# A change to a kernel

A Trainium2 kernel in Tile. Each change is traced through the code before it is run; then its result is given, and at the end why.

## The inputs

From the reference program:

~~~python
kernel_name = 'mk_decoder_preln_d1_seqx_r4_2e1123'
~~~

The reference program's inputs, by name, type and shape:

~~~text
x: float32 [32, 112, 256]
ctx_1024: float32 [32, 375, 256]
mask_BxSxS2_ik1: int32 [32, 112, 375]
L0_attn_norm1_w: float32 [256]
L0_attn_Wq: float32 [256, 256]
L0_attn_Wk: float32 [256, 256]
L0_attn_Wv: float32 [256, 256]
L0_attn_beta_w: float32 [256, 1]
L0_attn_beta_b: float32 [1]
L0_attn_Wo: float32 [256, 256]
L0_attn_alpha_logit: float32 [256]
L0_attn_norm2_w: float32 [256]
L0_attn_w_gate: float32 [256, 512]
L0_attn_w_up: float32 [256, 512]
L0_attn_w_down: float32 [512, 256]
L0_xattn_wq: float32 [256, 256]
L0_xattn_wk: float32 [256, 256]
L0_xattn_wv: float32 [256, 256]
L0_xattn_w_out: float32 [256, 256]
L0_ffn_gate_w: float32 [6, 256]
L0_ffn_gate_b: float32 [6]
L0_ffn_ew1: float32 [6, 256, 256]
L0_ffn_ew2: float32 [6, 256, 256]
L0_ffn_ew3: float32 [6, 256, 256]
L0_ffn_fc1: float32 [256, 256]
L0_ffn_fc2: float32 [256, 256]
L0_ffn_fc3: float32 [256, 256]
~~~

## The kernel

This version passes the check below. Parts that the changes do not touch are left out, as marked.

~~~python
from contextlib import ExitStack
import concourse.bass as bass
import concourse.tile as tile
from concourse import mybir
from concourse.masks import make_identity
from concourse._compat import with_exitstack
F32 = mybir.dt.float32
I32 = mybir.dt.int32
U32 = mybir.dt.uint32
AF = mybir.ActivationFunctionType
ALU = mybir.AluOpType
AX = mybir.AxisListType
PSUM = bass.MemoryType.PSUM
P = 128
GB = 4
NEG = -1.0e9
BIG = 3.0e38
@with_exitstack
def tile_decoder(ctx: ExitStack, tc: tile.TileContext, t: dict, out: bass.AP):
    nc = tc.nc
    x, ctxT, mask = t["x"], t["ctxT"], t["mask"]
    B, T, D = x.shape
    SK = ctxT.shape[2]
    H, HD = 16, 16
    NE = t["gate_wT"].shape[1]
    HID = t["w_gate"].shape[1]
    NC = D // P
    NT = GB * T
    KC = 3
    KP = SK // KC
    groups = B // GB
    SB = (groups - 1) * GB
    TM = P
    NTM = (2 * SB * T + NE * (TM - 1)) // TM
    NL = (SB * T + TM - 1) // TM
    CAP = NL * TM
    const = ctx.enter_context(tc.tile_pool(name="const", bufs=1))
    io = ctx.enter_context(tc.tile_pool(name="io", bufs=2))
    tok = ctx.enter_context(tc.tile_pool(name="tok", bufs=1))
    feat = ctx.enter_context(tc.tile_pool(name="feat", bufs=1))
    att = ctx.enter_context(tc.tile_pool(name="att", bufs=2))
    moe = ctx.enter_context(tc.tile_pool(name="moe", bufs=2))
    small = ctx.enter_context(tc.tile_pool(name="small", bufs=2))
    ps = ctx.enter_context(tc.tile_pool(name="ps", bufs=8, space=PSUM))
    dram = ctx.enter_context(tc.tile_pool(name="dram", bufs=1, space=bass.MemoryType.DRAM))
    early = ExitStack()
    dlt = early.enter_context(tc.tile_pool(name="dlt", bufs=1))
    lists = [dram.tile([NE * CAP, 1], F32, name=f"lists_{i}") for i in range(2 * GB)]
    rows = dram.tile([SB * T, D], F32, name="rows")
    results = dram.tile([2 * SB * T + NTM * TM, D], F32, name="results")
    kept = [dram.tile([GB, T, D], F32, name=f"kept_{g}") for g in range(groups - 1)]
    ctx.enter_context(tc.manual_schedule(engines={mybir.EngineType.PE}))
    spent = [0.0]
    def matmul(dst, lhsT, rhs, start=True, stop=True):
        n = 1
        for k in dst.shape[1:]:
            n *= k
        spent[0] += 2 * max(0.125, 0.017 + n / 1200)
        nc.tensor.matmul(dst, lhsT, rhs, start=start, stop=stop)
    def transpose(dst, src, one):
        spent[0] += 0.13
        nc.tensor.transpose(dst, src, one)
    def bank(name):
        return ps.tile([P, 512], F32, tag="bank", name=name)
    def load_x(g):
        xt = io.tile([T, GB, D], F32, tag="x", name=f"x_{g}", bufs=3)
        for b in range(1 if g else GB):
            some = slice(0, GB) if g else slice(b, b + 1)
            nc.sync.dma_start(out=xt[:, some], in_=x[g * GB : (g + 1) * GB][some].rearrange("b t d -> t b d"))
        return xt
    def load_ctx(b):
        cT = io.tile([P, NC, SK], F32, tag="cT", name=f"cT_{b}")
        nc.sync.dma_start(out=cT, in_=ctxT[b].rearrange("(c p) k -> p c k", p=P))
        mk = io.tile([T, SK], I32, tag="mk", name=f"mk_{b}")
        nc.sync.dma_start(out=mk, in_=mask[b])
        return cT, mk
    def weight(key):
        w = t[key]
        k, n = w.shape
        sb = const.tile([P, k // P, n], F32, tag=key, name=f"w_{key}")
        nc.sync.dma_start(out=sb, in_=w.rearrange("(c p) n -> p c n", p=P))
        return sb
    def expert_weights(e):
        for key, sb in (("ew1T", ew13[:, e, :, 0]), ("ew3T", ew13[:, e, :, 1]), ("ew2T", ew2[:, e])):
            nc.sync.dma_start(out=sb, in_=t[key][e].rearrange("(c p) n -> p c n", p=P))
    def per_feature(key):
        sb = const.tile([P, NC], F32, tag=key, name=f"v_{key}")
        nc.sync.dma_start(out=sb, in_=t[key].rearrange("(c p) -> p c", p=P))
        return sb
    x_next = load_x(0)
    n1 = per_feature("norm1_w")
    al = per_feature("alpha_logit")
    nbb = const.tile([T, 1], F32, tag="nbb", name="nbb")
    nc.sync.dma_start(out=nbb, in_=t["beta_b"].partition_broadcast(T))
    wk, wq, wv = weight("Wk"), weight("Wq"), weight("Wv")
    nwb = const.tile([T, D], F32, tag="nwb", name="nwb")
    wb = tok.tile([T, D], F32, tag="h", name="wb", bufs=3)
    nc.sync.dma_start(out=nwb, in_=t["beta_w"].rearrange("d o -> (d o)").partition_broadcast(T))
    nc.sync.dma_start(out=wb, in_=t["norm1_w"].partition_broadcast(T))
    nc.gpsimd.tensor_tensor(nwb, nwb, wb, ALU.mult)
    ctx_first = load_ctx(0)
    xwk, xwv = weight("xwkT"), weight("xwvT")
    n2 = per_feature("norm2_w")
    wo = weight("Wo")
    w_gate, w_up, w_down = weight("w_gate"), weight("w_up"), weight("w_down")
    xwq, xwo = weight("xwqT"), weight("xwoT")
    ctx_second = load_ctx(1)
    x_second = load_x(1)
    gb = const.tile([T, NE], F32, tag="gb", name="gb")
    nc.sync.dma_start(out=gb, in_=t["gate_b"].partition_broadcast(T))
    w_route = weight("gate_wT")
    fc1, fc2, fc3 = weight("fc1T"), weight("fc2T"), weight("fc3T")
    MI = t["ew1T"].shape[2]
    ident = const.tile([P, P], F32, tag="ident", name="ident")
    make_identity(nc, ident)
    causal = const.tile([T, T], F32, tag="causal", name="causal")
    nc.gpsimd.memset(causal, 1.0)
    nc.gpsimd.affine_select(
        out=causal, in_=causal, pattern=[[1, T]], compare_op=ALU.is_ge, fill=0.0, base=0, channel_multiplier=-1
    )
    sub = const.tile([P, P], F32, tag="sub", name="sub")
    nc.gpsimd.memset(sub, 0.0)
    first = sub.rearrange("p (n h) -> p n h", h=2)[:, :, 0]
    nc.gpsimd.affine_select(
        out=first, in_=first, pattern=[[-2, P // 2]], compare_op=ALU.not_equal, fill=1.0, base=-1, channel_multiplier=1
    )
    levels = []
    s = 2
    while s < T:
        n = P // (2 * s)
        lv = const.tile([P, P], F32, tag=f"lv{s}", name=f"lv{s}")
# ... lines 132 to 144 left out
    before = const.tile([T, NE, NE], F32, tag="before", name="before")
# ... lines 146 to 150 left out
    earlier = const.tile([T, T], F32, tag="earlier", name="earlier")
    nc.vector.tensor_tensor(earlier, causal, ident[:T, :T], ALU.subtract)
    ones = const.tile([T, P], F32, tag="ones", name="ones")
    nc.vector.memset(ones, 1.0)
    zeros = att.tile([TM, NE * NL], F32, tag="neg", name="zeros")
# ... lines 156 to 158 left out
    number = const.tile([T, 2, SB], F32, tag="number", name="number")
# ... lines 160 to 162 left out
    head = const.tile([P, NE], F32, tag="head", name="head")
    nc.gpsimd.iota(head, pattern=[[CAP, NE]], base=0, channel_multiplier=0, allow_small_or_imprecise_dtypes=True)
    free = const.tile([P, NE], F32, tag="free", name="free")
    nc.vector.tensor_copy(free, head)
    row_f = const.tile([T, 2, SB], F32, tag="row_f", name="row_f")
    row_i = const.tile([T, 2, SB], U32, tag="row_i", name="row_i")
    gate = const.tile([T, 2, SB], F32, tag="gate", name="gate")
    qscale = const.tile([P, 2], F32, tag="qscale", name="qscale")
    nc.vector.tensor_reduce(
        out=qscale, in_=ident.rearrange("p (j r k) -> p r j k", r=2, k=HD), axis=AX.XY, op=ALU.add
    )
    nc.vector.tensor_scalar_mul(qscale, qscale, 1.0 / HD**0.5)
    vxs = [const.tile([KP, KC, H // 2, 3, HD], F32, tag=f"vx{i}", name=f"vx{i}") for i in range(2)]
    for vx in vxs:
        nc.gpsimd.memset(vx[:, :, :, 1, :], 0.0)
    alpha = const.tile([P, NC], F32, tag="alpha", name="alpha")
    keep = const.tile([P, NC], F32, tag="keep", name="keep")
    nc.scalar.activation(alpha, al, AF.Exp, scale=-1.0)
    nc.vector.tensor_scalar_add(alpha, alpha, 1.0)
    nc.vector.reciprocal(alpha, alpha)
    nc.vector.tensor_scalar(keep, alpha, -1.0, 1.0, ALU.mult, ALU.add)
    nc.vector.tensor_scalar_mul(nbb, nbb, -1.0)
    def stat(tag, n=GB):
        return small.tile([T, n], F32, tag=tag, name=tag)
    def rsqrt_of(dst, v):
        n = v.shape[1]
        guess = stat("rs_i", n)
        nc.vector.tensor_scalar(guess.bitcast(I32), v.bitcast(I32), 1, None, ALU.logical_shift_right)
        nc.vector.tensor_scalar(guess.bitcast(I32), guess.bitcast(I32), -1.0, float(0x5F3759DF), ALU.mult, ALU.add)
        y, u = guess, stat("rs_u", n)
        for i in range(3):
            nc.vector.tensor_tensor(u, y, y, ALU.mult)
            nc.vector.scalar_tensor_tensor(u, u, -0.5, v, ALU.mult, ALU.mult)
            to = dst if i == 2 else guess
            nc.vector.scalar_tensor_tensor(to, u, 1.5, y, ALU.add, ALU.mult)
    def layernorm(dst, src, rms=None):
        st = small.tile([T, GB, 6], F32, tag="bst", name="bst")
        mv = small.tile([T, GB, 2], F32, tag="bmv", name="bmv")
        for b in range(GB):
            nc.vector.bn_stats(out=st[:, b, :], in_=src[:, b, :])
            nc.vector.bn_aggr(out=mv[:, b, :], in_=st[:, b, :])
        both = stat("both", 2 * GB)
        nc.vector.tensor_scalar_add(both[:, :GB], mv[:, :, 1], 1e-5)
        n = GB
        if rms is not None:
            nc.vector.scalar_tensor_tensor(both[:, GB:], both[:, :GB], 1e-6, mv[:, :, 1], ALU.mult, ALU.add)
            n = 2 * GB
        r = stat("rstd", 2 * GB)
        rsqrt_of(r[:, :n], both[:, :n])
        for b in range(GB):
            nc.vector.tensor_scalar(
                dst[:, b, :], src[:, b, :], mv[:, b, 0:1], r[:, b : b + 1], ALU.subtract, ALU.mult
            )
        if rms is not None:
            off = stat("off")
            nc.vector.scalar_tensor_tensor(off, mv[:, :, 0], -1.0, r[:, GB:], ALU.mult, ALU.mult)
            for b in range(GB):
                nc.scalar.activation(
                    rms[:, b, :], src[:, b, :], AF.Identity, bias=off[:, b : b + 1], scale=r[:, GB + b : GB + b + 1]
                )
    def to_features(src, scale=None):
        dst = feat.tile([P, NC, NT], F32, tag="nT", name="nT", bufs=3)
        for c in range(NC):
            pt = bank("pt")
            for b in range(GB):
                transpose(pt[:, b * T : (b + 1) * T], src[:, b, c * P : (c + 1) * P], ident[:T, :T])
            if c % 2 == 0:
                if scale is None:
                    nc.vector.tensor_copy(dst[:, c, :], pt[:, :NT])
                else:
                    nc.vector.tensor_scalar_mul(dst[:, c, :], pt[:, :NT], scale[:, c : c + 1])
            elif scale is None:
                nc.scalar.copy(dst[:, c, :], pt[:, :NT])
            else:
                nc.scalar.activation(dst[:, c, :], pt[:, :NT], AF.Copy, scale=scale[:, c : c + 1])
        return dst
    def project(dst, w, m, src):
        for c in range(NC):
            matmul(dst, w[:, c, m * P : (m + 1) * P], src[:, c, :], start=(c == 0), stop=(c == NC - 1))
    def back(dst, srcT, w, b):
        n = w.shape[1]
        for c in range(n):
            matmul(dst, srcT[:, c, b * T : (b + 1) * T], w[:, c, :], start=(c == 0), stop=(c == n - 1))
    def bcast(v, n):
        return v.unsqueeze(2).to_broadcast([v.shape[0], v.shape[1], n])
    def over_batches(m):
        return m.unsqueeze(1).to_broadcast([m.shape[0], GB, m.shape[1]])
    def delta_block(g, xt):
        a = dlt.tile([T, GB, D], F32, tag="a", name=f"a_{g}")
        h = tok.tile([T, GB, D], F32, tag="h", name=f"h_{g}", bufs=3)
        layernorm(a, xt, h)
        plain = nc.vector if g == 0 else nc.gpsimd
        hb = dlt.tile([T, GB, D], F32, tag="u", name=f"hb_{g}")
        plain.tensor_tensor(hb, h, over_batches(nwb), ALU.mult)
        beta = stat("beta")
        nc.vector.tensor_reduce(out=beta, in_=hb, axis=AX.X, op=ALU.add)
        nc.scalar.activation(beta, beta, AF.Exp, bias=nbb, scale=-1.0)
        nc.vector.tensor_scalar_add(beta, beta, 1.0)
        nc.vector.reciprocal(beta, beta)
        yield
        hT = to_features(h, n1)
        yield
        qk = dlt.tile([P, 2 * NC, NT], F32, tag="qk", name=f"qk_{g}")
        qT, kT = qk[:, :NC], qk[:, NC:]
        vE = dlt.tile([P, NC, NT], F32, tag="vo", name=f"vE_{g}")
# ... lines 268 to 277 left out
        for m in range(NC):
            pv = bank("pv")
            project(pv[:, :NT], wv, m, hT)
            vs = dlt.tile([P, NT], F32, tag="vs", name=f"vs_{g}_{m}")
# ... lines 282 to 288 left out
        G = dlt.tile([T, GB, T], F32, tag="G", name=f"G_{g}")
        A = dlt.tile([T, GB, T], F32, tag="A", name=f"A_{g}")
# ... lines 291 to 306 left out
            )
        sq = dlt.tile([T, GB, T], F32, tag="C", name=f"sq_{g}", bufs=2)
        plain.tensor_tensor(sq, G, over_batches(ident[:T, :T]), ALU.mult)
        ss = stat("ss")
        nc.vector.tensor_reduce(out=ss, in_=sq, axis=AX.X, op=ALU.add)
        nc.vector.tensor_scalar_max(ss, ss, 1e-24)
        br2 = stat("br2")
        nc.vector.reciprocal(br2, ss)
        nc.vector.tensor_tensor(br2, br2, beta, ALU.mult)
        br = stat("br")
        rsqrt_of(br, ss)
        nc.vector.tensor_tensor(br, br, beta, ALU.mult)
        X = dlt.tile([T, GB, T], F32, tag="X", name=f"X_{g}")
        W = dlt.tile([T, GB, T], F32, tag="W", name=f"W_{g}", bufs=2)
        plain.tensor_tensor(W, G, over_batches(sub[:T, :T]), ALU.mult)
        plain.tensor_tensor(W, W, bcast(br2, T), ALU.mult)
        plain.tensor_tensor(X, over_batches(ident[:T, :T]), W, ALU.subtract)
        yield
        yield
        def between_halves(i):
            C = dlt.tile([T, GB, T], F32, tag="C", name=f"C_{g}_{i}", bufs=2)
            nc.gpsimd.tensor_tensor(C, G, over_batches(levels[i][:T, :T]), ALU.mult)
            return C
        C = between_halves(0)
        for i in range(len(levels)):
            pw = bank("pw")
            for b in range(GB):
                matmul(pw[:T, b * T : (b + 1) * T], C[:, b, :], X[:, b, :], start=True, stop=True)
            W = dlt.tile([T, GB, T], F32, tag="W", name=f"W_{g}_{i}", bufs=2)
            nc.vector.tensor_tensor(W, pw[:T, :NT].rearrange("p (b t) -> p b t", b=GB), bcast(br2, T), ALU.mult)
# ... lines 337 to 339 left out
            Y = dlt.tile([T, GB, T], F32, tag="Y", name=f"Y_{g}_{i}")
            nc.scalar.copy(Y.rearrange("p b t -> p (b t)"), py[:T, :NT])
            yield
            if i < len(levels) - 1:
                px = bank("px")
                for b in range(GB):
                    matmul(px[:T, b * T : (b + 1) * T], Y[:, b, :], W[:, b, :], start=True, stop=True)
                Xf = X.rearrange("p b t -> p (b t)")
                nc.vector.tensor_tensor(Xf, Xf, px[:T, :NT], ALU.subtract)
                C = between_halves(i + 1)
# ... lines 350 to 356 left out
        V = tok.tile([T, GB, D], F32, tag="h", name=f"V_{g}", bufs=3)
        U = dlt.tile([T, GB, D], F32, tag="u", name=f"U_{g}")
# ... lines 359 to 378 left out
        oT = dlt.tile([P, NC, NT], F32, tag="vo", name=f"oT_{g}")
# ... lines 380 to 387 left out
        x1 = dlt.tile([T, GB, D], F32, tag="u", name=f"x1_{g}")
        for b2 in range(GB // 2):
# ... lines 390 to 393 left out
            nc.vector.tensor_tensor(
                x1[:, two, :], a[:, two, :], pw[:T].rearrange("p (b d) -> p b d", b=2), ALU.add
            )
        h2 = tok.tile([T, GB, D], F32, tag="h", name=f"h2_{g}", bufs=3)
        r2 = stat("r2")
        for b in range(GB):
            nc.scalar.activation(
                h2[:, b, :], x1[:, b, :], AF.Square, scale=1.0 / D**0.5, accum_out=r2[:, b : b + 1]
            )
        ms = stat("ms")
        nc.vector.tensor_scalar_add(ms, r2, 1e-6)
        rsqrt_of(r2, ms)
        for b in range(GB):
            nc.scalar.activation(h2[:, b, :], x1[:, b, :], AF.Copy, scale=r2[:, b : b + 1])
        yield
        yield
        yield
        h2T = to_features(h2, n2)
        yield
        gT = dlt.tile([P, HID // P, NT], F32, tag="qk", name=f"gT_{g}")
        for m in range(HID // P):
            gated(gT[:, m, :], w_gate, w_up, m, h2T)
            yield
        nc.gpsimd.tensor_tensor(xt, xt, x1, ALU.add)
        for b2 in range(GB // 2):
            pd = bank("pd")
            for i in range(2):
                back(pd[:T, i * D : (i + 1) * D], gT, w_down, 2 * b2 + i)
            two = slice(2 * b2, 2 * b2 + 2)
            nc.vector.tensor_tensor(
                xt[:, two, :], xt[:, two, :], pd[:T].rearrange("p (b d) -> p b d", b=2), ALU.add
            )
            yield
    def silu(dst, v):
        nc.scalar.activation(dst, v, AF.Tanh, scale=0.5)
        nc.vector.scalar_tensor_tensor(dst, dst, 1.0, v, ALU.add, ALU.mult)
    def gated(dst, w1, w3, m, aT):
        p1, p3 = bank("pg1"), bank("pg3")
        project(p1[:, :NT], w1, m, aT)
        project(p3[:, :NT], w3, m, aT)
        silu(dst, p1[:, :NT])
        nc.vector.scalar_tensor_tensor(dst, dst, 0.5, p3[:, :NT], ALU.mult, ALU.mult)
    def queries(g, xt):
        a2 = tok.tile([T, GB, D], F32, tag="h", name=f"a2_{g}", bufs=3)
        layernorm(a2, xt)
        yield
        yield
        aT = to_features(a2)
        yield
        qz_of[g] = qz = feat.tile([P, 2, NC, NT], F32, tag="qz", name=f"qz_{g}", bufs=2)
        for m in range(NC):
            pq = bank("pxq")
            project(pq[:, :NT], xwq, m, aT)
            nc.vector.tensor_scalar_mul(qz[:, 0, m, :], pq[:, :NT], qscale[:, 0:1])
            nc.scalar.activation(qz[:, 1, m, :], pq[:, :NT], AF.Copy, scale=qscale[:, 1:2])
        yield
    def keys_values(b):
        cT, mk = ctx_of.pop(b)
        neg = att.tile([T, SK], F32, tag="neg", name=f"neg_{b}")
        first = nc.vector.tensor_scalar(neg, mk, 1.0, NEG, ALU.is_equal, ALU.mult)
        if b < 2:
            tc.keep_in_program_order(first)
        flip = small.tile([T, 1], F32, tag="flip", name=f"flip_{b}")
        nc.vector.tensor_reduce(out=flip, in_=neg, axis=AX.X, op=ALU.max)
        nc.vector.tensor_scalar(flip, flip, -1.0, -1.0, ALU.is_gt, ALU.mult)
        kx = att.tile([P, NC, SK], F32, tag="kx", name=f"kx_{b}")
        vx = vxs[b % 2]
        kv_of[b] = (neg, flip), kx, vx
        for m in range(NC):
            pk = bank("pxk")
            project(pk[:, :SK], xwk, m, cT)
            nc.scalar.copy(kx[:, m, :], pk[:, :SK])
            yield
        for kc in range(KC):
            pv = bank("pxv")
            for c in range(NC):
                matmul(
                    pv[:KP, :D], cT[:, c, kc * KP : (kc + 1) * KP], xwv[:, c, :], start=(c == 0), stop=(c == NC - 1)
                )
            nc.vector.tensor_copy(
                vx[:, kc, :, 0::2, :], pv[:KP, :D].rearrange("p (h r d) -> p h r d", r=2, d=HD)
            )
            yield
    def scores(n):
        b, m, r = quads[n]
        if b not in sums_of:
            sums_of[b] = small.tile([T, H], F32, tag="sums", name=f"sums_{b}")
        (neg, flip), kx, _ = kv_of[b]
        qz = qz_of[b // GB]
        cols = slice((b % GB) * T, (b % GB + 1) * T)
        e = att.tile([T, 4, SK], F32, tag="e", name=f"e_{b}_{m}{r}", bufs=3)
        nmx = small.tile([T, 4], F32, tag="nmx", name="nmx")
        four = [bank("psc") for _ in range(4)]
        for j in range(4):
            rows = slice(32 * j, 32 * j + 32)
            nc.tensor.matmul(four[j][:T, :SK], qz[rows, r, m, cols], kx[rows, m, :], start=True, stop=True)
        for j in range(4):
            hd = 8 * m + 2 * j + r
            nc.vector.tensor_tensor_reduce(
                e[:, j, :], four[j][:T, :SK], neg, flip, BIG, ALU.add, ALU.min, nmx[:, j : j + 1]
            )
            nc.scalar.activation(
                e[:, j, :], e[:, j, :], AF.Exp, scale=-1.0, bias=nmx[:, j : j + 1],
                accum_out=sums_of[b][:, hd : hd + 1],
            )
        e_of[n] = e
    def turned(n):
        b, m, r = quads[n]
        e = e_of.pop(n)
        eT_of[n] = eT = att.tile([KP, KC, 4, T], F32, tag="eT", name=f"eT_{b}_{m}{r}")
        for kc in range(KC):
            pt = bank("pet")
            for j in range(4):
                nc.tensor.transpose(pt[:KP, j * T : (j + 1) * T], e[:, j, kc * KP : (kc + 1) * KP], ident[:T, :T])
            dst = eT[:, kc].rearrange("p j t -> p (j t)")
            nc.scalar.copy(dst, pt[:KP, :NT])
    def product(n):
        b, m, r = quads[n]
        eT, vx = eT_of.pop(n), kv_of[b][2]
        if b not in po_of:
            po = bank(f"po_{b}")
            po_of[b] = po[:, : NC * T].rearrange("p (m t) -> p m t", m=NC)
        for kc in range(KC):
            for j in range(4):
                pair_of = vx[:, kc, 4 * m + j].rearrange("p h d -> p (h d)")
                nc.tensor.matmul(
                    po_of[b][32 * j : 32 * j + 32, m, :],
                    pair_of[:, HD * r : HD * r + 32],
                    eT[:, kc, j, :],
                    start=(r == 0 and kc == 0),
                    stop=(r == 1 and kc == KC - 1),
                )
    def cross_out(b):
        xt, i = x_of[b // GB], b % GB
        rs = small.tile([T, H], F32, tag="rs", name="rs")
        nc.vector.reciprocal(rs, sums_of.pop(b))
        wide = io.tile([T, H, HD], F32, tag="mk", name=f"wide_{b}")
        nc.vector.tensor_copy(wide, bcast(rs, HD))
        of = wide.rearrange("p h d -> p (h d)")
        yield
        pt = bank("pot")
        for c in range(NC):
            transpose(pt[:, c * T : (c + 1) * T], of[:, c * P : (c + 1) * P], ident[:T, :T])
        rT = att.tile([P, NC, T], F32, tag="oTx", name=f"oTx_{b}", bufs=1)
        nc.scalar.copy(rT.rearrange("p c t -> p (c t)"), pt[:, : NC * T])
        nc.vector.tensor_tensor(rT, po_of.pop(b), rT, ALU.mult)
        yield
        pw = bank("pxo")
        back(pw[:T, :D], rT, xwo, 0)
        nc.vector.tensor_tensor(xt[:, i, :], xt[:, i, :], pw[:T, :D], ALU.add)
        yield
    def route(g, aT):
        pr = bank("pr")
        for b in range(GB):
            back(pr[:T, b * NE : (b + 1) * NE], aT, w_route, b)
        prob = small.tile([T, GB, NE], F32, tag="prob", name=f"prob_{g}")
        nc.vector.tensor_tensor(
            prob, pr[:T, : GB * NE].rearrange("p (b e) -> p b e", b=GB), over_batches(gb), ALU.add
        )
        nc.scalar.activation(prob, prob, AF.Exp, scale=-1.0)
        nc.vector.tensor_scalar_add(prob, prob, 1.0)
        nc.vector.reciprocal(prob, prob)
        shape = [T, GB, NE, NE]
        others = prob.unsqueeze(2).to_broadcast(shape)
        own = prob.unsqueeze(3).to_broadcast(shape)
        above = small.tile(shape, F32, tag="above", name=f"above_{g}", bufs=1)
        same = small.tile(shape, F32, tag="same", name=f"same_{g}", bufs=1)
        nc.vector.tensor_tensor(above, others, own, ALU.is_gt)
        nc.vector.tensor_tensor(same, others, own, ALU.is_equal)
        nc.vector.tensor_tensor(same, same, before.unsqueeze(1).to_broadcast(shape), ALU.mult)
        nc.vector.tensor_tensor(above, above, same, ALU.add)
        place = small.tile([T, GB, NE], F32, tag="place", name=f"place_{g}")
        nc.vector.tensor_reduce(out=place, in_=above, axis=AX.X, op=ALU.add)
        ge = small.tile([T, GB, NE], F32, tag="ge", name=f"ge_{g}")
        nc.vector.scalar_tensor_tensor(ge, place, 1.5, prob, ALU.is_lt, ALU.mult)
        ws = stat("ws")
        nc.vector.tensor_reduce(out=ws, in_=ge, axis=AX.X, op=ALU.add)
        nc.vector.tensor_scalar_add(ws, ws, 1e-8)
        nc.vector.reciprocal(ws, ws)
        nc.vector.tensor_tensor(ge, ge, bcast(ws, NE), ALU.mult)
        return place, ge
    def dispatch(g, a3, place, ge):
# ... lines 576 to 579 left out
        pick = small.tile([T, 2, GB, NE], F32, tag="pick", name=f"pick_{g}", bufs=1)
        work = small.tile([T, 2, GB, NE], F32, tag="work", name=f"work_{g}", bufs=1)
        taken = small.tile([T, GB, NE], F32, tag="taken", name=f"taken_{g}", bufs=1)
# ... lines 583 to 593 left out
        rank = small.tile([T, GB, NE], F32, tag="rank", name=f"rank_{g}", bufs=1)
# ... lines 595 to 608 left out
    def ffn(g, e, aT, w1, w3, w2, emit):
        n = w2.shape[1]
        hT = moe.tile([P, n, NT], F32, tag="hT", name=f"hT_{g}_{e}")
        for m in range(n):
            gated(hT[:, m, :], w1, w3, m, aT)
            yield
        for b2 in range(GB // 2):
            pd = bank("pe2")
            for i in range(2):
                back(pd[:T, i * D : (i + 1) * D], hT, w2, 2 * b2 + i)
            emit(b2, pd)
            yield
    def shared(g, acc, aT, first=lambda: None):
        def emit(b2, pd):
            two = slice(2 * b2, 2 * b2 + 2)
            nc.vector.tensor_tensor(
                acc[:, two, :], acc[:, two, :], pd[:T].rearrange("p (b d) -> p b d", b=2), ALU.add
            )
        for i, _ in enumerate(ffn(g, NE, aT, fc1, fc2, fc3, emit)):
            yield
            if i == 0:
                first()
                yield
    def store(g, acc):
        nc.sync.dma_start(out=out[g * GB : (g + 1) * GB].rearrange("b t d -> t b d"), in_=acc)
    def normed(g, acc):
        a3 = tok.tile([T, GB, D], F32, tag="h", name=f"a3_{g}", bufs=3)
        layernorm(a3, acc)
        return a3
    def mixture_sparse(g, acc):
        a3 = normed(g, acc)
        yield
        aT = to_features(a3)
        yield
        places = dispatch(g, a3, *route(g, aT))
        next(places)
        yield
        yield from shared(g, acc, aT, lambda: next(places, None))
        nc.sync.dma_start(out=kept[g].rearrange("b t d -> t b d"), in_=acc)
    def mixture_dense(g, acc):
        a3 = normed(g, acc)
        yield
        aT = to_features(a3)
        _, ge = route(g, aT)
        for e in range(NE):
            def emit(b2, pd):
                for i in range(2):
                    b = 2 * b2 + i
                    nc.vector.scalar_tensor_tensor(
                        acc[:, b, :], pd[:T, i * D : (i + 1) * D], ge[:, b, e : e + 1], acc[:, b, :],
                        ALU.mult, ALU.add,
                    )
            yield from ffn(g, e, aT, ew13[:, e, :, 0], ew13[:, e, :, 1], ew2[:, e], emit)
        yield from shared(g, acc, aT)
    def tables():
        def tab(name, shape, dt=F32):
            return late.tile(shape, dt, tag=name, name=name)
        gathers = []
        at = tab("at", [1, NTM])
        nc.gpsimd.iota(at, pattern=[[1, NTM]], base=0, channel_multiplier=0, allow_small_or_imprecise_dtypes=True)
        line = tab("line", [NTM, 1])
        nc.gpsimd.iota(line, pattern=[[0, 1]], base=0, channel_multiplier=1, allow_small_or_imprecise_dtypes=True)
# ... lines 671 to 674 left out
        more = att.tile([P, NE, NL], F32, tag="e", name="more", bufs=3)
# ... lines 676 to 678 left out
        tiles = tab("tiles", [P, NE])
# ... lines 680 to 698 left out
        over = att.tile(shape, F32, tag="e", name="over", bufs=3)
# ... lines 700 to 708 left out
        for i, table in enumerate(lists):
            part = late.tile([NTM, TM], F32, tag=("xg", "xg", "xg", "xg", "xT", "xT", "hs", "hs")[i],
# ... lines 711 to 742 left out
        for _ in range(4):
# ... lines 744 to 746 left out
    def gather(i, take):
        xg = late.tile([TM, D], F32, tag="xg", name=f"xg_{i}", bufs=4)
        nc.gpsimd.indirect_dma_start(
            out=xg, out_offset=None, in_=rows[:],
            in_offset=bass.IndirectOffsetOnAxis(ap=take[:, i : i + 1], axis=0),
        )
        return xg
    def sparse_tiles(take, put, which, xgs):
        w13 = ew13.rearrange("p e c j n -> p (e c j n)")
        w2 = ew2.rearrange("p e c n -> p (e c n)")
        CH = MI // P
        xTs, hs, hTs, at, scatters = {}, {}, {}, {}, []
        def turn(src, tag, pool, name, n, on_act):
            pt = bank(name)
            for c in range(n):
                transpose(pt[:, c * TM : (c + 1) * TM], src[:, c * P : (c + 1) * P], ident)
            dst = pool.tile([P, n, TM], F32, tag=tag, name=name, bufs=2)
            if on_act:
                nc.scalar.copy(dst.rearrange("p c t -> p (c t)"), pt[:, : n * TM])
            else:
                nc.vector.tensor_copy(dst.rearrange("p c t -> p (c t)"), pt[:, : n * TM])
            return dst
        def up(i):
# ... lines 770 to 779 left out
            h = late.tile([TM, MI], F32, tag="hs", name=f"hs_{i}", bufs=3)
# ... lines 781 to 783 left out
        def down(i):
# ... lines 785 to 790 left out
            y = late.tile([TM, D], F32, tag="y", name=f"y_{i}", bufs=3)
# ... lines 792 to 811 left out
    def combine():
        homes = [(io, "x", 3), (att, "e", 3), (att, "eT", 2), (feat, "qz", 2)] * 2 + [(tok, "h", 3)]
        def ask(g):
            three = []
            for i in range(3):
                pool, tag, bufs = homes[(3 * g + i) % len(homes)]
                h = pool.tile([T, GB, D], F32, tag=tag, name=f"back_{g}_{i}", bufs=bufs)
                if i == 0:
                    src = kept[g].rearrange("b t d -> t b d")
                else:
                    at = ((i - 1) * SB + g * GB) * T
                    src = results[at : at + GB * T].rearrange("(b t) d -> t b d", t=T)
                nc.sync.dma_start(out=h, in_=src)
                three.append(h)
            return three
        asked = [ask(0), ask(1)]
        for g in range(groups - 1):
            if g + 2 < groups - 1:
                asked.append(ask(g + 2))
            xk, *ys = asked[g]
            yield
            for b in range(GB):
                i = g * GB + b
                for c in range(2):
                    nc.vector.scalar_tensor_tensor(
                        xk[:, b], ys[c][:, b], gate[:, c, i : i + 1], xk[:, b], ALU.mult, ALU.add
                    )
                yield
            store(g, xk)
    quads = [(b, m, r) for b in range(B) for m in range(NC) for r in range(2)]
    per = len(quads) // groups
    each = per // GB
    x_of, ctx_of = {0: x_next, 1: x_second}, {0: ctx_first, 1: ctx_second}
    qz_of, kv_of, sums_of, e_of, eT_of, po_of = {}, {}, {}, {}, {}, {}
    def chained(*parts):
        for part in parts:
            yield from part
    def drain(stream):
        for _ in stream:
            pass
    costs = []
    def metered(stream):
        before = spent[0]
        for _ in stream:
            costs.append(spent[0] - before)
            yield
            before = spent[0]
    def ahead(g):
        yield from delta_block(g, x_of[g])
        yield from queries(g, x_of[g])
    early_kv = chained(keys_values(0), keys_values(1))
    for i, _ in enumerate(metered(ahead(0))):
        for _ in range({5: 2, 8: 1, 10: 1, 12: 1, 14: 1, 16: 1, 22: 2, 33: 1}.get(i, 0)):
            next(early_kv, None)
    drain(early_kv)
    def loads():
        for e in range(NE):
            expert_weights(e)
            yield
    idle = [cost < 0.3 for cost in costs]
    costs = [max(cost, 1.4) for cost in costs]
    four_out, mixed = 4 * 5 * 1.1, 9 * 1.7
    main, others, out_of, kv = ahead(1), iter(()), iter(()), iter(())
    at = 0
    for n in range(len(quads) + 2):
        g, i = divmod(n, per)
        b, q = divmod(n, each)
        last = g >= groups - 1
        if i == 0:
            gone = 0.0
        if i == 0 and 0 < g < groups:
            drain(main)
            others = mixture_sparse(g - 1, x_of[g - 1])
            if g < groups - 1:
                main, at = following, 1
            else:
                early.close()
                late = ctx.enter_context(tc.tile_pool(name="late", bufs=1))
                ew13 = late.tile([P, NE, NC, 2, MI], F32, tag="ew13", name="ew13")
                ew2 = late.tile([P, NE, MI // P, D], F32, tag="ew2", name="ew2")
                tiles = tables()
                main = loads()
        side, mains, pauses = [], [], 0
        if q == 1:
            if b + 2 < B:
                ctx_of[b + 2] = load_ctx(b + 2)
            if b + 1 < B and b + 1 not in kv_of:
                kv = keys_values(b + 1)
        if b > 0:
            side += [kv] * (0, 2, 2, 1)[q]
        if last:
            mains.append(main)
            side += [others] * ((0, 0, 0, 1, 1, 1, 2, 1, 1, 1, 1, 0, 0, 0, 0, 0)[i] if g < groups else 0)
            side += [tiles] * ((0, 0, 0, 0, 0, 0, 0, 1, 1, 1, 0, 1, 4, 4, 4, 4)[i] if g < groups else 3)
        else:
            if g > 0 and i in (3, 4, 5, 7, 8, 9, 10, 11, 12):
                side.append(others)
            if i == 13 and g + 2 < groups:
                x_of[g + 2] = load_x(g + 2)
                following = ahead(g + 2)
            whole = sum(costs) + (four_out + mixed if g else 0.75 * four_out)
            want = whole * (i + 1) / per - sum(1.1 if x is kv else 1.7 for x in side) - gone
            gone += sum(1.1 if x is kv else 1.7 for x in side)
            while at < len(costs) and len(mains) < 3 and (want > costs[at] / 2 or not mains):
                if idle[at]:
                    pauses += 1
                mains.append(main)
                want -= costs[at]
                gone += costs[at]
                at += 1
        if q == 1 and b > 0:
            out_of = cross_out(b - 1)
            next(out_of)
        if n > 1:
            turned(n - 2)
        def filler(first):
            for pile in (first, mains if first is side else side):
                if pile:
                    next(pile.pop(0), None)
                    return
        asked, until = n >= len(quads), spent[0]
        if mains and (pauses or last):
            next(mains.pop(0), None)
            filler(side)
        else:
            filler(mains)
        if spent[0] == until and not asked:
            scores(n)
            asked = True
        if n > 1:
            product(n - 2)
        filler(side if len(side) >= len(mains) else mains)
        if not asked:
            scores(n)
        if q == 2:
            drain(out_of)
        while mains or side:
            for pile in (side, mains):
                if pile:
                    next(pile.pop(0), None)
        if q == 1:
            next(out_of, None)
        if i == per - 1 and g + 2 < groups:
            drain(main)
            next(following)
    for _ in range(2):
        next(tiles)
    drain(out_of)
    dense = mixture_dense(groups - 1, x_of[groups - 1])
    next(dense)
    drain(tiles)
    rest = combine()
    next(rest)
    for _ in dense:
        next(rest, None)
    store(groups - 1, x_of[groups - 1])
    drain(rest)
def _layout(inputs):
    import numpy as np
    a = {k: np.asarray(v) for k, v in inputs.items()}
    swap = lambda v: np.ascontiguousarray(np.swapaxes(v, -1, -2))
    return {
        "x": a["x"],
        "ctxT": swap(a["ctx_1024"]),
# ... lines 976 to 1001 left out
def kernel(**inputs):
# ... lines 1003 to 1007 left out
    for name, v in _layout(inputs).items():
        v = np.ascontiguousarray(v)
        arrays[f"in_{name}_dram"] = v
        args[name] = nc.dram_tensor(f"in_{name}_dram", v.shape, mybir.dt.from_np(v.dtype), kind="ExternalInput").ap()
    out = nc.dram_tensor("out_0_dram", args["x"].shape, F32, kind="ExternalOutput").ap()
# ... lines 1013 to 1017 left out
~~~

## The check

Each version is built for the chip and then run in the instruction-level simulator with its race detector on. The run must end, and the outputs must be finite and agree with the reference within bounds. A version can fail by a data race, a semaphore race, a deadlock, NaN or inf, wrong values, a read of memory that it has not written, or a refusal by the build. The simulator fills memory that was never written with NaN and refuses most reads of bytes that still belong to an earlier tile. Tile gives a tile its slot at its first write; tiles of one tag take their slots in the order in which the code first writes them, while other ready work may be reordered; a deadlock over slots is found when the kernel is built.

## Change 1, to the kernel above

~~~diff
--- before.py
+++ after.py
@@ -68,12 +68,16 @@
             some = slice(0, GB) if g else slice(b, b + 1)
             nc.sync.dma_start(out=xt[:, some], in_=x[g * GB : (g + 1) * GB][some].rearrange("b t d -> t b d"))
         return xt
-    def load_ctx(b):
+    def load_keys(b):
         cT = io.tile([P, NC, SK], F32, tag="cT", name=f"cT_{b}")
         nc.sync.dma_start(out=cT, in_=ctxT[b].rearrange("(c p) k -> p c k", p=P))
+        return cT
+    def load_mask(b):
         mk = io.tile([T, SK], I32, tag="mk", name=f"mk_{b}")
         nc.sync.dma_start(out=mk, in_=mask[b])
-        return cT, mk
+        return mk
+    def load_ctx(b):
+        return load_keys(b), load_mask(b)
     def weight(key):
         w = t[key]
         k, n = w.shape
@@ -92,19 +96,21 @@
     al = per_feature("alpha_logit")
     nbb = const.tile([T, 1], F32, tag="nbb", name="nbb")
     nc.sync.dma_start(out=nbb, in_=t["beta_b"].partition_broadcast(T))
+    xwk = weight("xwkT")
+    ctx_first = load_keys(0)
+    xwv = weight("xwvT")
     wk, wq, wv = weight("Wk"), weight("Wq"), weight("Wv")
     nwb = const.tile([T, D], F32, tag="nwb", name="nwb")
     wb = tok.tile([T, D], F32, tag="h", name="wb", bufs=3)
     nc.sync.dma_start(out=nwb, in_=t["beta_w"].rearrange("d o -> (d o)").partition_broadcast(T))
     nc.sync.dma_start(out=wb, in_=t["norm1_w"].partition_broadcast(T))
     nc.gpsimd.tensor_tensor(nwb, nwb, wb, ALU.mult)
-    ctx_first = load_ctx(0)
-    xwk, xwv = weight("xwkT"), weight("xwvT")
+    ctx_first = ctx_first, load_mask(0)
+    ctx_second = load_ctx(1)
     n2 = per_feature("norm2_w")
     wo = weight("Wo")
     w_gate, w_up, w_down = weight("w_gate"), weight("w_up"), weight("w_down")
     xwq, xwo = weight("xwqT"), weight("xwoT")
-    ctx_second = load_ctx(1)
     x_second = load_x(1)
     gb = const.tile([T, NE], F32, tag="gb", name="gb")
     nc.sync.dma_start(out=gb, in_=t["gate_b"].partition_broadcast(T))
@@ -182,6 +188,7 @@
     nc.vector.reciprocal(alpha, alpha)
     nc.vector.tensor_scalar(keep, alpha, -1.0, 1.0, ALU.mult, ALU.add)
     nc.vector.tensor_scalar_mul(nbb, nbb, -1.0)
+    ctx.enter_context(tc.manual_schedule(engines={mybir.EngineType.DVE, mybir.EngineType.Activation}))
     def stat(tag, n=GB):
         return small.tile([T, n], F32, tag=tag, name=tag)
     def rsqrt_of(dst, v):
@@ -201,6 +208,8 @@
         for b in range(GB):
             nc.vector.bn_stats(out=st[:, b, :], in_=src[:, b, :])
             nc.vector.bn_aggr(out=mv[:, b, :], in_=st[:, b, :])
+            if b == GB // 2 - 1:
+                yield
         both = stat("both", 2 * GB)
         nc.vector.tensor_scalar_add(both[:, :GB], mv[:, :, 1], 1e-5)
         n = GB
@@ -209,6 +218,7 @@
             n = 2 * GB
         r = stat("rstd", 2 * GB)
         rsqrt_of(r[:, :n], both[:, :n])
+        yield
         for b in range(GB):
             nc.vector.tensor_scalar(
                 dst[:, b, :], src[:, b, :], mv[:, b, 0:1], r[:, b : b + 1], ALU.subtract, ALU.mult
@@ -250,10 +260,11 @@
     def delta_block(g, xt):
         a = dlt.tile([T, GB, D], F32, tag="a", name=f"a_{g}")
         h = tok.tile([T, GB, D], F32, tag="h", name=f"h_{g}", bufs=3)
-        layernorm(a, xt, h)
+        yield from layernorm(a, xt, h)
         plain = nc.vector if g == 0 else nc.gpsimd
         hb = dlt.tile([T, GB, D], F32, tag="u", name=f"hb_{g}")
         plain.tensor_tensor(hb, h, over_batches(nwb), ALU.mult)
+        yield
         beta = stat("beta")
         nc.vector.tensor_reduce(out=beta, in_=hb, axis=AX.X, op=ALU.add)
         nc.scalar.activation(beta, beta, AF.Exp, bias=nbb, scale=-1.0)
@@ -307,21 +318,22 @@
             )
         sq = dlt.tile([T, GB, T], F32, tag="C", name=f"sq_{g}", bufs=2)
         plain.tensor_tensor(sq, G, over_batches(ident[:T, :T]), ALU.mult)
+        yield
         ss = stat("ss")
         nc.vector.tensor_reduce(out=ss, in_=sq, axis=AX.X, op=ALU.add)
         nc.vector.tensor_scalar_max(ss, ss, 1e-24)
         br2 = stat("br2")
         nc.vector.reciprocal(br2, ss)
         nc.vector.tensor_tensor(br2, br2, beta, ALU.mult)
-        br = stat("br")
-        rsqrt_of(br, ss)
-        nc.vector.tensor_tensor(br, br, beta, ALU.mult)
         X = dlt.tile([T, GB, T], F32, tag="X", name=f"X_{g}")
         W = dlt.tile([T, GB, T], F32, tag="W", name=f"W_{g}", bufs=2)
         plain.tensor_tensor(W, G, over_batches(sub[:T, :T]), ALU.mult)
         plain.tensor_tensor(W, W, bcast(br2, T), ALU.mult)
         plain.tensor_tensor(X, over_batches(ident[:T, :T]), W, ALU.subtract)
         yield
+        br = stat("br")
+        rsqrt_of(br, ss)
+        nc.vector.tensor_tensor(br, br, beta, ALU.mult)
         yield
         def between_halves(i):
             C = dlt.tile([T, GB, T], F32, tag="C", name=f"C_{g}_{i}", bufs=2)
@@ -405,6 +417,7 @@
         rsqrt_of(r2, ms)
         for b in range(GB):
             nc.scalar.activation(h2[:, b, :], x1[:, b, :], AF.Copy, scale=r2[:, b : b + 1])
+        nc.gpsimd.tensor_tensor(xt, xt, x1, ALU.add)
         yield
         yield
         yield
@@ -414,7 +427,6 @@
         for m in range(HID // P):
             gated(gT[:, m, :], w_gate, w_up, m, h2T)
             yield
-        nc.gpsimd.tensor_tensor(xt, xt, x1, ALU.add)
         for b2 in range(GB // 2):
             pd = bank("pd")
             for i in range(2):
@@ -435,7 +447,7 @@
         nc.vector.scalar_tensor_tensor(dst, dst, 0.5, p3[:, :NT], ALU.mult, ALU.mult)
     def queries(g, xt):
         a2 = tok.tile([T, GB, D], F32, tag="h", name=f"a2_{g}", bufs=3)
-        layernorm(a2, xt)
+        yield from layernorm(a2, xt)
         yield
         yield
         aT = to_features(a2)
@@ -448,17 +460,9 @@
             nc.scalar.activation(qz[:, 1, m, :], pq[:, :NT], AF.Copy, scale=qscale[:, 1:2])
         yield
     def keys_values(b):
-        cT, mk = ctx_of.pop(b)
-        neg = att.tile([T, SK], F32, tag="neg", name=f"neg_{b}")
-        first = nc.vector.tensor_scalar(neg, mk, 1.0, NEG, ALU.is_equal, ALU.mult)
-        if b < 2:
-            tc.keep_in_program_order(first)
-        flip = small.tile([T, 1], F32, tag="flip", name=f"flip_{b}")
-        nc.vector.tensor_reduce(out=flip, in_=neg, axis=AX.X, op=ALU.max)
-        nc.vector.tensor_scalar(flip, flip, -1.0, -1.0, ALU.is_gt, ALU.mult)
+        cT, mk = ctx_of[b]
         kx = att.tile([P, NC, SK], F32, tag="kx", name=f"kx_{b}")
         vx = vxs[b % 2]
-        kv_of[b] = (neg, flip), kx, vx
         for m in range(NC):
             pk = bank("pxk")
             project(pk[:, :SK], xwk, m, cT)
@@ -473,7 +477,15 @@
             nc.vector.tensor_copy(
                 vx[:, kc, :, 0::2, :], pv[:KP, :D].rearrange("p (h r d) -> p h r d", r=2, d=HD)
             )
-            yield
+            if kc < KC - 1:
+                yield
+        neg = att.tile([T, SK], F32, tag="neg", name=f"neg_{b}")
+        nc.vector.tensor_scalar(neg, mk, 1.0, NEG, ALU.is_equal, ALU.mult)
+        flip = small.tile([T, 1], F32, tag="flip", name=f"flip_{b}")
+        nc.vector.tensor_reduce(out=flip, in_=neg, axis=AX.X, op=ALU.max)
+        nc.vector.tensor_scalar(flip, flip, -1.0, -1.0, ALU.is_gt, ALU.mult)
+        kv_of[b] = (neg, flip), kx, vx
+        yield
     def scores(n):
         b, m, r = quads[n]
         if b not in sums_of:
@@ -487,7 +499,10 @@
         for j in range(4):
             rows = slice(32 * j, 32 * j + 32)
             nc.tensor.matmul(four[j][:T, :SK], qz[rows, r, m, cols], kx[rows, m, :], start=True, stop=True)
+        e_of[n] = e
         for j in range(4):
+            if j == 2:
+                yield
             hd = 8 * m + 2 * j + r
             nc.vector.tensor_tensor_reduce(
                 e[:, j, :], four[j][:T, :SK], neg, flip, BIG, ALU.add, ALU.min, nmx[:, j : j + 1]
@@ -496,7 +511,6 @@
                 e[:, j, :], e[:, j, :], AF.Exp, scale=-1.0, bias=nmx[:, j : j + 1],
                 accum_out=sums_of[b][:, hd : hd + 1],
             )
-        e_of[n] = e
     def turned(n):
         b, m, r = quads[n]
         e = e_of.pop(n)
@@ -631,12 +645,9 @@
                 yield
     def store(g, acc):
         nc.sync.dma_start(out=out[g * GB : (g + 1) * GB].rearrange("b t d -> t b d"), in_=acc)
-    def normed(g, acc):
+    def mixture_sparse(g, acc):
         a3 = tok.tile([T, GB, D], F32, tag="h", name=f"a3_{g}", bufs=3)
-        layernorm(a3, acc)
-        return a3
-    def mixture_sparse(g, acc):
-        a3 = normed(g, acc)
+        yield from layernorm(a3, acc)
         yield
         aT = to_features(a3)
         yield
@@ -646,7 +657,8 @@
         yield from shared(g, acc, aT, lambda: next(places, None))
         nc.sync.dma_start(out=kept[g].rearrange("b t d -> t b d"), in_=acc)
     def mixture_dense(g, acc):
-        a3 = normed(g, acc)
+        a3 = tok.tile([T, GB, D], F32, tag="h", name=f"a3_{g}", bufs=3)
+        yield from layernorm(a3, acc)
         yield
         aT = to_features(a3)
         _, ge = route(g, aT)
@@ -861,7 +873,7 @@
         yield from queries(g, x_of[g])
     early_kv = chained(keys_values(0), keys_values(1))
     for i, _ in enumerate(metered(ahead(0))):
-        for _ in range({5: 2, 8: 1, 10: 1, 12: 1, 14: 1, 16: 1, 22: 2, 33: 1}.get(i, 0)):
+        for _ in range({2: 4, 4: 1, 9: 2, 26: 2, 37: 1}.get(i, 0)):
             next(early_kv, None)
     drain(early_kv)
     def loads():
@@ -869,8 +881,8 @@
             expert_weights(e)
             yield
     idle = [cost < 0.3 for cost in costs]
-    costs = [max(cost, 1.4) for cost in costs]
-    four_out, mixed = 4 * 5 * 1.1, 9 * 1.7
+    costs = [0.7 if cost < 0.3 else max(cost, 1.4) for cost in costs]
+    four_out, mixed = 4 * 5 * 1.1, 10 * 1.7
     main, others, out_of, kv = ahead(1), iter(()), iter(()), iter(())
     at = 0
     for n in range(len(quads) + 2):
@@ -891,30 +903,29 @@
                 ew2 = late.tile([P, NE, MI // P, D], F32, tag="ew2", name="ew2")
                 tiles = tables()
                 main = loads()
-        side, mains, pauses = [], [], 0
+        side, mains, busy = [], [], 0
         if q == 1:
             if b + 2 < B:
                 ctx_of[b + 2] = load_ctx(b + 2)
-            if b + 1 < B and b + 1 not in kv_of:
+            if b + 1 < B and b > 0:
                 kv = keys_values(b + 1)
         if b > 0:
             side += [kv] * (0, 2, 2, 1)[q]
         if last:
             mains.append(main)
-            side += [others] * ((0, 0, 0, 1, 1, 1, 2, 1, 1, 1, 1, 0, 0, 0, 0, 0)[i] if g < groups else 0)
+            side += [others] * ((0, 0, 1, 2, 1, 1, 2, 1, 1, 1, 1, 0, 0, 0, 0, 0)[i] if g < groups else 0)
             side += [tiles] * ((0, 0, 0, 0, 0, 0, 0, 1, 1, 1, 0, 1, 4, 4, 4, 4)[i] if g < groups else 3)
         else:
-            if g > 0 and i in (3, 4, 5, 7, 8, 9, 10, 11, 12):
-                side.append(others)
+            if g > 0:
+                side += [others] * (0, 0, 1, 2, 1, 1, 0, 1, 1, 1, 1, 1, 1, 0, 0, 0)[i]
             if i == 13 and g + 2 < groups:
                 x_of[g + 2] = load_x(g + 2)
                 following = ahead(g + 2)
             whole = sum(costs) + (four_out + mixed if g else 0.75 * four_out)
             want = whole * (i + 1) / per - sum(1.1 if x is kv else 1.7 for x in side) - gone
             gone += sum(1.1 if x is kv else 1.7 for x in side)
-            while at < len(costs) and len(mains) < 3 and (want > costs[at] / 2 or not mains):
-                if idle[at]:
-                    pauses += 1
+            while at < len(costs) and busy < 3 and (want > costs[at] / 2 or not mains):
+                busy += not idle[at]
                 mains.append(main)
                 want -= costs[at]
                 gone += costs[at]
@@ -922,33 +933,27 @@
         if q == 1 and b > 0:
             out_of = cross_out(b - 1)
             next(out_of)
+        turn = [0]
+        def filler():
+            was = spent[0]
+            while spent[0] == was and (mains or side):
+                pile = (mains, side)[turn[0] % 2] or mains or side
+                next(pile.pop(0), None)
+                if spent[0] != was:
+                    turn[0] += 1
         if n > 1:
             turned(n - 2)
-        def filler(first):
-            for pile in (first, mains if first is side else side):
-                if pile:
-                    next(pile.pop(0), None)
-                    return
-        asked, until = n >= len(quads), spent[0]
-        if mains and (pauses or last):
-            next(mains.pop(0), None)
-            filler(side)
-        else:
-            filler(mains)
-        if spent[0] == until and not asked:
-            scores(n)
-            asked = True
+        filler()
         if n > 1:
             product(n - 2)
-        filler(side if len(side) >= len(mains) else mains)
-        if not asked:
-            scores(n)
+        soft = scores(n) if n < len(quads) else iter(())
+        next(soft, None)
+        filler()
+        drain(soft)
         if q == 2:
             drain(out_of)
         while mains or side:
-            for pile in (side, mains):
-                if pile:
-                    next(pile.pop(0), None)
+            filler()
         if q == 1:
             next(out_of, None)
         if i == per - 1 and g + 2 < groups:
@@ -958,7 +963,8 @@
         next(tiles)
     drain(out_of)
     dense = mixture_dense(groups - 1, x_of[groups - 1])
-    next(dense)
+    for _ in range(3):
+        next(dense)
     drain(tiles)
     rest = combine()
     next(rest)
~~~

### Trace

1. Hunks in order.
- `load_ctx` splits into `load_keys` (io tag "cT") and `load_mask` (io tag "mk").
- The load order of xwk, cT_0, xwv, mk_0 and context 1 changes; these are sync-queue DMAs into const and io.
- `manual_schedule(engines={DVE, Activation})` is entered after the constants.
- `layernorm` becomes a generator with two yields, and all its callers use `yield from`.
- `delta_block`: extra yields, `br` moved past one yield, and the gpsimd `xt += x1` moved before the gated part.
- `keys_values`: `ctx_of.pop` becomes a lookup; neg, flip and `kv_of[b]` move to the end.
- `scores` becomes a generator with a yield at j == 2, and `e_of[n]` is set earlier.
- `normed` is removed; the two mixtures call `layernorm` themselves.
- The early_kv table, costs, `mixed`, side counts and `filler` change, as does the kv condition. `next(dense)` runs three times.

2. Load order. `ctx_first = load_keys(0)` is later paired by `ctx_first = ctx_first, load_mask(0)`, so `cT, mk = ctx_of[b]` unpacks properly. mk_0 and mk_1 are the first two "mk" tiles, and io has `bufs=2`. Every weight still has its own tag. This closes.

3. `layernorm` generator. Do all callers run it? delta_block, queries, mixture_sparse and mixture_dense each use `yield from layernorm(...)`. In mixture_dense there are two inner yields plus one outer, and `for _ in range(3): next(dense)` stops at the outer one, where the old single `next` stopped. Closed.

4. Moved `br`. It reads `ss` and `beta`, both written earlier. Its next readers lie after the second yield; part of that region is left out, but it stays after `br` in the text. The stat tags "rs_i" and "rs_u" are used in one piece inside `rsqrt_of`, with no yield between. Closed.

5. Moved `xt += x1`. x1 is written by the DVE before h2, and xt is not read by the gated part. The later DVE adds of `pd` into xt come after it, and Tile orders them as dependencies. The sum is the same. Closed.

6. `keys_values` yields. NC = 2 and KC = 3 (the 16 heads of 16 make D = 256): two yields for m, two for kc 0 and 1, one at the end, so five as before. The side counts `(0, 2, 2, 1)[q]` give 2+2+1 = 5, so `kv_of[b+1]` exists at the end of q = 3, before `scores` of b+1. Early: 4+1+2+2+1 = 10, then `drain(early_kv)`. Key 1 is made there, so starting new generators from b = 1 is right. Closed.

7. vx reuse. vx[(b+1)%2] is last read by product of quad 4b-1, at n = 4b+1. The first vx write is the third `next`, at n = 4b+2. The order holds.

8. `scores` halves and PSUM. Four "psc" banks are taken; after the first half two are pending until `drain(soft)`. At most two po banks are live, so four are held, leaving four for a filler, whose gated step takes two for `pg1`/`pg3`, and these are released by earlier DVE and ACT work. `e_of[n]` is popped only two trips later. No cycle is found here.

9. `filler` at the end: `while mains or side: filler()` empties both lists, because each call pops at least one entry. It terminates.

10. The new in-order DVE against slots. Take the "mk" tag, which has two users: `mk = io.tile([T, SK], I32, tag="mk"...)` and `wide = io.tile([T, H, HD], F32, tag="mk"...)`, both with two slots. First writes in code order:
- before the loop: mk_0, mk_1;
- n = 1 (b=0, q=1): `ctx_of[b + 2] = load_ctx(b + 2)` gives mk_2;
- n = 5 (b=1, q=1): load_ctx(3) gives mk_3, then `out_of = cross_out(b - 1); next(out_of)` gives wide_0.

mk_2 takes mk_0's slot, freed by the neg_0 read. mk_3 takes mk_1's slot, freed by neg_1. Both readers are in the early part, so they pass.

11. Who frees a slot for wide_0? The two slots hold mk_2 and mk_3. The only reader of mk_2 is `nc.vector.tensor_scalar(neg, mk, 1.0, NEG, ALU.is_equal, ALU.mult)` in keys_values(2). That generator is created at n = 5, and its neg line is now reached only by the fifth `next`, at n = 7 (q = 3). The reader of mk_3 is in keys_values(3), at n = 11. The wide_0 write is `nc.vector.tensor_copy(wide, bcast(rs, HD))`, emitted before the first yield of cross_out, at n = 5.

Both the wide_0 copy and the neg_2 read are on the DVE. With the DVE under `manual_schedule`, the copy must issue first, while it needs the slot that neg_2 releases. neg_2 stands behind it.

12. Could wide_0 get its slot earlier than mk_3? Tiles of one tag are first written in code order, and load_ctx(3) precedes `cross_out(0)` in the same trip. So mk_3 goes first. Could mk_2 be freed by anything else? Its only accesses are its DMA and the neg_2 read. Could the old version survive? There, only PE was in program order, and the scheduler could lift neg_2 (which needs only mk_2 and a "neg" slot) above the wide_0 copy. The reordering that resolved the cycle is what the change takes away. Moving neg to the end only deepens it: even at the generator's start, neg_2 would follow `next(out_of)`.

13. Does the second `manual_schedule` apply to this loop? It is entered on `ctx` before the helper functions and stays open through the whole body. The removal of `keep_in_program_order(first)` fits with DVE order being kept. The builder's handling of two nested calls is not printed; the plain reading is that DVE and Activation join in. If the inner call replaced the outer, DVE would still be ordered and the cycle would stand.

14. Remaining places. "cT": cT_3 at n = 5 needs cT_1 released, whose PE readers are early. "neg": neg_2 needs a slot whose earlier user ends with scores of b = 0, at n = 3. "h" with three slots: some readers lie in left-out lines of delta_block, so that count is not completed. Data order is by Tile, so no race or wrong value appears.

15. Weighing. Values, yields and banks hold. The cycle in steps 10 and 11 is met on every schedule at n = 5: the wide_0 copy waits for a slot of "mk", which only a later DVE instruction releases. Slots are assigned at build time, so the build should report a deadlock before any simulation.

Verdict before the run: it deadlocks (chance of passing: 6 in 100).

### Result

The version deadlocked.

~~~text
DeadlockException: Deadlock detected!
Tile x_3_3427 (needed by I-3428, InstDMACopy from kernel.py::69) is waiting for a slot of tag 'x' of pool 'io' (bufs=3); all of that tag's slots are held by x_0_103, x_1_151, x_2_1853.
Tile cT_4_1547 (needed by I-1548, InstDMACopy from kernel.py::73) is waiting for a slot of tag 'cT' of pool 'io' (bufs=2); all of that tag's slots are held by cT_2_848, cT_3_1167.
Tile wide_0_1173 (needed by I-1174, InstTensorCopy from kernel.py::545) is waiting for a slot of tag 'mk' of pool 'io' (bufs=2); all of that tag's slots are held by mk_2_850, mk_3_1169.
If the tiles on a line above must be live at the same time, raise bufs= for their tag or give some of them another tag.
  line 1019, in kernel: with tile.TileContext(nc) as tc:
~~~

## Trying a fix

Steps 10 and 11 found it: wide_0_1173 waits for tag mk, whose bufs=2 are held by mk_2_850 and mk_3_1169. The x_3_3427 and cT_4_1547 lines are loads queued behind that stall. Each mask must be loaded one batch later, leaving wide a slot.

~~~diff
--- before.py
+++ after.py
@@ -907,6 +907,7 @@
         if q == 1:
             if b + 2 < B:
-                ctx_of[b + 2] = load_ctx(b + 2)
+                ctx_of[b + 2] = load_keys(b + 2)
             if b + 1 < B and b > 0:
+                ctx_of[b + 1] = ctx_of[b + 1], load_mask(b + 1)
                 kv = keys_values(b + 1)
         if b > 0:
~~~

The first writes become mk_0, mk_1, mk_2, wide_0, mk_3, wide_1. At n = 5 mk_2 and wide_0 take slots freed by neg_0 and neg_1; at n = 9 neg_2, from n = 7, and wide_0 are done. No space is added and the pair still unpacks. The x and cT lines should clear too. The risk is a second cycle in tag h, some of whose readers are left out, now that DVE and Activation order is fixed. Chance of passing: 77 in 100.

The patched version passed the check.

The pass confirms that the order mk_2, wide_0, mk_3 removes the deadlock, and that x_3 and cT_4 hid no second one; the patched version was not run on a chip. The patch cures the fault and gives up lead: mask 2 is requested at n = 5, not n = 1, and read at n = 7. "Each mask must be loaded one batch later" is too strong: a tag of its own for `wide` would also break the cycle, given the space.

## Why change 1 failed

The rule comes from the check's text: tiles of one tag are first written in code order. An engine kept in program order therefore cannot issue a write whose slot is released only by its own later instruction. The DVE order comes from the added `manual_schedule`. Before the change the same two-slot tag stood, but only PE was in program order, so the neg_2 read could be lifted above the wide_0 copy.

On a chip. The build stops while the instructions are being ordered, so no program exists and nothing reaches a chip.

The trace in hindsight. The trace's forecast was right, and steps 10 and 11 decided it: the order mk_2, mk_3, wide_0 and the reads at n = 7 and n = 11 recount correctly. Step 13 rested on a plain reading of nested `manual_schedule` calls; the result fits DVE being ordered. Step 8 (banks) and the "h" count in step 14 rest partly on left-out lines. The failed build did not settle them; the patched version passed with both unchanged, so they hold for the check. Step 14 followed "cT" only to cT_3, and did not reach cT_4, which the message lists as waiting; the pass shows that it was downstream.

To carry over. When a change puts an engine into program order, list for each shared pool tag the first writes in code order and the instruction that releases each slot. If an instruction on that engine waits, directly or through other engines, for a slot of a tag, and the release of each of that tag's slots needs a later instruction on the same engine, the build deadlocks.
